# A change to a kernel

A Trainium2 kernel in raw Bass. Each change is traced through the code before it is run; then its result is given, and at the end why.

## The inputs

From the reference program:

~~~python
kernel_name = 'mk_macaron_d1_jaxref_r8_ac37a9'
_drawn_inputs = setup_inputs
def setup_inputs(seed: int=0):
    np.random.seed(seed)
    _w = jnp.asarray
    def _L0_attn_setup():
        import jax, jax.numpy as jnp
        import numpy as np
        D_MODEL = 128
        NUM_HEADS = 16
        D_K = D_MODEL // NUM_HEADS
        BATCH, SEQ = (2, 256)
        key = jax.random.key(seed)
        k = jax.random.split(key, 5)
        std = np.sqrt(2.0 / (D_MODEL + D_MODEL)).astype(np.float32)
        return {'x': jax.random.normal(k[0], (BATCH, SEQ, D_MODEL), dtype=jnp.float32), 'WQ': jax.random.normal(k[1], (D_MODEL, D_MODEL), dtype=jnp.float32) * std, 'WK': jax.random.normal(k[2], (D_MODEL, D_MODEL), dtype=jnp.float32) * std, 'WV': jax.random.normal(k[3], (D_MODEL, D_MODEL), dtype=jnp.float32) * std, 'WO': jax.random.normal(k[4], (D_MODEL, D_MODEL), dtype=jnp.float32) * std}
    _L0_attn_in = _L0_attn_setup()
    def _L0_ffn_setup():
        import jax, jax.numpy as jnp
        import numpy as np
        B, T, D, H, E, TOPK = (2, 256, 128, 256, 8, 2)
        key = jax.random.key(seed)
        ks = jax.random.split(key, 5)
        s_in = 1.0 / np.sqrt(D)
        s_hid = 1.0 / np.sqrt(H)
        return {'x': jax.random.normal(ks[0], (B, T, D), dtype=jnp.float32), 'gate_w': jax.random.normal(ks[1], (E, D), dtype=jnp.float32) * s_in, 'w1': jax.random.normal(ks[2], (E, H, D), dtype=jnp.float32) * s_in, 'w2': jax.random.normal(ks[3], (E, D, H), dtype=jnp.float32) * s_hid, 'w3': jax.random.normal(ks[4], (E, H, D), dtype=jnp.float32) * s_in}
    _L0_ffn_in = _L0_ffn_setup()
    _d = {'L0_attn_x': _L0_attn_in['x'], 'L0_attn_WQ': _L0_attn_in['WQ'], 'L0_attn_WK': _L0_attn_in['WK'], 'L0_attn_WV': _L0_attn_in['WV'], 'L0_attn_WO': _L0_attn_in['WO'], 'L0_ffn_gate_w': _L0_ffn_in['gate_w'], 'L0_ffn_w1': _L0_ffn_in['w1'], 'L0_ffn_w2': _L0_ffn_in['w2'], 'L0_ffn_w3': _L0_ffn_in['w3']}
    _x0 = _d['L0_attn_x']
    _d['L0_attn_x'] = jax.random.normal(jax.random.fold_in(jax.random.key(seed), 1), (16, 256, 128), dtype=_x0.dtype)
    del _x0
    return _d
def setup_inputs(seed=0):
    import zlib
    import numpy as np
    out = dict(_drawn_inputs(seed))
    spreads = {}
    factors = {}
    for name, (base, spread) in spreads.items():
        noise = np.random.default_rng([zlib.crc32(name.encode()), seed]).standard_normal(out[name].shape)
        drawn = base * np.exp(spread * noise) if base else spread * noise
        out[name] = jnp.asarray(drawn.astype(out[name].dtype))
    for name, factor in factors.items():
        out[name] = (out[name] * factor).astype(out[name].dtype)
    return out
~~~

## The kernel

This version passes the check below. Parts that the changes do not touch are left out, as marked.

~~~python
from contextlib import ExitStack
import numpy as np
import concourse.bass as bass
from concourse import mybir
F32 = mybir.dt.float32
F16 = mybir.dt.float16
BF16 = mybir.dt.bfloat16
I32 = mybir.dt.int32
ALU = mybir.AluOpType
ACT = mybir.ActivationFunctionType
AX = mybir.AxisListType
P = 128
# ... lines 13 to 16 left out
TILES = 4
GTOK = TILES * P
CHUNKS = E * HID // P
LAG = 3
HG = 4
PAIRS = 8
# ... lines 23 to 32 left out
RT = (12, 16, 16, 10)
# ... lines 34 to 46 left out
U_DENSE = (0, E * BLOCKS[0] + sum(NT))
U_END = U_DENSE[1] + E * BLOCKS[1]
T_DENSE = (0, BLOCKS[0])
# ... lines 50 to 54 left out
D_YG = 4
# ... lines 56 to 65 left out
def build_macaron(nc, x_in, w_up1, w_up3, w_down, w_small, out, batches):
# ... lines 67 to 70 left out
    qk_rows = [nc.dram_tensor(f"qk_rows{k}", (P, 4, GTOK), F16, kind="Internal").ap() for k in range(2)]
    sorted_y = [nc.dram_tensor(f"sorted_y{k}", (rows[k], D), F32, kind="Internal").ap() for k in range(SETS)]
    ctx = ExitStack()
    with ctx:
        def sb(name, shape, dt):
            return ctx.enter_context(nc.sbuf_tensor(name, shape, dt))
        def sem(name):
            return ctx.enter_context(nc.semaphore(name))
# ... lines 79 to 101 left out
        before = sb("before", [P, E, E], F32)
# ... lines 103 to 140 left out
        qksplit = sb("qksplit", [P, 2, 4, GTOK], F16)
        zc = sb("zc", [P, 2, 2, PAIRS, GTOK], F16)
# ... lines 143 to 149 left out
        ot = sb("ot", [P, 2, HG, SEQ], F32)
        rden = sb("rden", [P, 2, HEADS], F32)
        on = sb("on", [P, 2, D], F32)
        ob = sb("ob", [P, SEQ], F32)
        wstage = zc[:, :, :, :, :].rearrange("p a b c d -> p (a b c d)").bitcast(F32)[:, 0:12 * 512]\
            .rearrange("p (k n) -> p k n", n=512)
        taken = [0]
        def part_of(n, shape, dt=F16):
            size = n * int(np.prod(shape)) // (1 if dt is F32 else 2)
# ... lines 159 to 161 left out
            if dt is not F32:
# ... lines 163 to 173 left out
        xt_second = qksplit[:, :, :, :].rearrange("p a b c -> p (a b c)")[:, 0:D_XT * 2 * SLOTS]\
# ... lines 175 to 200 left out
        m0_freed = sem("m0_freed")
# ... lines 202 to 246 left out
        exp_done = sem("exp_done")
        pv_done = sem("pv_done")
        o_copied = sem("o_copied")
        m1_ready = sem("m1_ready")
        m1_freed = sem("m1_freed")
        rden_done = sem("rden_done")
        on_done = sem("on_done")
        x_attn = sem("x_attn")
        qk_stored = sem("qk_stored")
        zc_done = [sem("zc_done0"), sem("zc_done1")]
        vaug_set = sem("vaug_set")
        zc_set = sem("zc_set")
        out_done = sem("out_done")
        held = sem("held")
        def hold(eng, what, value):
            eng.wait_ge(what, value)
            eng.sem_inc(held, 1)
        def no_use(eng, use, count):
            if count is m1_freed:
# ... lines 266 to 277 left out
        def m0_use(g, which=0):
            if g < 2 or g == 2 and which < 3:
                return M0_ATT + 4 * g + which
            if g == groups - 1:
                return M0_ATT + (37, 38, 39, 42)[which]
            return M0_ATT + 6 * g - 6 + which + (2 if which == 3 else 0)
# ... lines 284 to 299 left out
        ADD_STEPS = RT[1] // 2
        GATHERS = ([(0, t, k) for t in range(RT[0]) for k in range(2)],
                   [(s, t, k) for s in (2, 3) for t in range(RT[s]) for k in range(2)])
# ... lines 303 to 307 left out
        def add_units(b):
            return [(1, 2 * b + v) for v in (0, 1)]
        def b_ok(b):
            return not isinstance(b, int) or b < batches
        def G_ok(g):
            return not isinstance(g, int) or g < groups
# ... lines 314 to 320 left out
        def m1_use(b):
            return 4 * b - 1
        def max_use(b):
            return m1_use(b) + 2
        M1_TAIL = m1_use(batches)
# ... lines 326 to 331 left out
        FRONT = HG // 2
        @block.sync
        def _(sp):
            xv = x_in.rearrange("(t p) d -> p t d", p=P)
            Xv = X[:, :].rearrange("p (t d) -> p t d", d=D)
            for g in range(groups):
                sp.dma_start(Xv[:, g * TILES:(g + 1) * TILES, :], xv[:, g * TILES:(g + 1) * TILES, :])\
                    .then_inc(x_loaded[g], 16)
                if g == 0:
                    sp.dma_start(wsmall_f[:, :], w_small).then_inc(small_loaded, 16)
            def fill(k):
                sp.dma_start(sorted_x[k].rearrange("(t p) d -> p t d", p=P),
                             zeros[:, :].unsqueeze(1).broadcast_to([P, rows[k] // P, 2 * D])).then_inc(zeroed[k], 16)
            sp.wait_ge(consts, 1)
            fill(0)
            for m in range(4):
                for n, w in enumerate((w_up1, w_up3, w_down)):
                    sp.dma_start(wstage[:, 3 * m + n, :], w[:, m * 512:(m + 1) * 512])\
                        .then_inc(w_loaded[3 * m + n], 16)
            fill(1)
            def blank_values():
                row_of = value_row[:, :, :].rearrange("p a b -> p (a b)")
                sp.dma_start(vaug[:, :, :, :, :].rearrange("p a b c d -> p (a b c d)").rearrange("p (n c) -> p n c", c=2 * D),
                             row_of.unsqueeze(1).broadcast_to([P, 16, 2 * D])).then_inc(vaug_set, 16)
            def blank_keys():
                sp.wait_ge(w_lo, 13)
                for par in range(2):
                    for side, what in ((0, zeros), (1, ones_h)):
                        sp.dma_start(zc[:, par, side].rearrange("p a b -> p (a b)").rearrange("p (n c) -> p n c", c=2 * D),
                                     what[:, :].unsqueeze(1).broadcast_to([P, 16, 2 * D])).then_inc(zc_set, 16)
            sp.wait_ge(consts, 18)
            blank_values()
            blank_keys()
            def load(s, i):
                x, loaded, _ = x_place(s, i)
                if tile_before(s, i) is not None:
                    sp.wait_ge(h3_ready, done(tile_before(s, i)))
                sp.dma_start_transpose(x, sorted_x[s][i * SLOTS:(i + 1) * SLOTS, :]).then_inc(loaded, 16)
            def store(s, i):
                y, _ = y_place(s, i)
# ... lines 372 to 394 stand in the diff
                for a in range(2):
                    r = HALF * (a + 1) - 1
                    sp.dma_start(zc[r:r + 1, (q // 2) % 2, 0, :, e * SEQ:(e + 1) * SEQ],
                                 negmax_t[a:HEADS:2, q % 2, :]).then_inc(m_placed, 16)
            def step(b, q, G):
                fresh = q % 2 == 1 and G_ok(G + 2)
# ... lines 401 to 409 stand in the diff
                        if max(j - D_XT, first_loads(s, i)) == k:
                            if i == 0:
                                sp.wait_ge(scattered[s], 16 * 2 * RT[s])
                            load(s, i)
                    if k >= LAG:
                        store(*tiles[k - LAG])
                    if beside:
                        beside(k)
                for tile in tiles[-LAG:]:
# ... lines 419 to 437 stand in the diff
                    fill(1 + b // 2)
            experts([(s, i) for s in (2, 3) for i in range(NT[s])])
            ov = out.rearrange("(t p) d -> p t d", p=P)
            def finished(t, n):
                sp.dma_start(ov[:, t:t + n, :], Xv[:, t:t + n, :]).then_inc(out_done, 16)
            def dense_finished(m):
                sp.wait_ge(y_added, done(Y_DENSE[1] + E * m + E - 1, D_Y))
                finished(D0[1] + 2 * m, 2)
            def routed_finished(s, t, n):
                sp.wait_ge(x_sum, 2 * (A_TILE[s] + t + n))
# ... lines 448 to 457 left out
            sp.wait_ge(out_done, 16 * 10)
        @block.gpsimd
        def _(pool):
# ... lines 461 to 499 left out
            def layer_norm(n):
                hold(pool, ln_mean, TILES * (n + 1))
                ps.tensor_scalar(var_eps[:, :], meanvar[:, :, 1], EPS, None, ALU.add).then_inc(eps_added, 1)
                pool.wait_ge(eps_added, done(n))
                ps.tensor_tensor(rstd[:, :], var_eps[:, :], minus_half[:, :], ALU.pow).then_inc(rstd_done, 1)
            def route_norm(s, g, buf):
                n = GROUPS * s + g
                hold(pool, r_mean, TILES * (n + 1))
                ps.tensor_scalar(r_var_eps[:, buf, :], r_meanvar[:, buf, :, 1], EPS, None, ALU.add)\
                    .then_inc(r_eps_added, 1)
                if s == 0:
                    ps.tensor_scalar(r_shift[:, buf, :], r_meanvar[:, buf, :, 0], -1.0, None, ALU.mult)\
                        .then_inc(r_shift_made, 1)
                pool.wait_ge(r_eps_added, done(n))
                ps.tensor_tensor(r_rstd[:, buf, :], r_var_eps[:, buf, :], minus_half[:, :], ALU.pow)\
                    .then_inc(r_rstd_done, 1)
                if s == 0:
                    pool.wait_ge(r_rstd_done, done(n))
                    pool.wait_ge(r_shift_made, n + 1)
                    ps.tensor_tensor(r_shift[:, buf, :], r_shift[:, buf, :], r_rstd[:, buf, :], ALU.mult)\
                        .then_inc(r_scaled, 1)
            FREE = 12
            def batch_pace(b, u):
                pool.wait_ge(st_ready, done(PAIRS * b + u))
# ... lines 524 to 528 left out
            def scatter(s, t, pace=None, ks=range(2)):
                if t == 0 and 0 in ks:
                    pool.wait_ge(rows_done, s + 1)
                    pool.wait_ge(xs_lo, GROUPS * (s // SECOND) + -(-(R0[s] + RT[s]) // TILES))
                    pool.wait_ge(zeroed[s], 16)
                for k in ks:
                    if pace is not None:
# ... lines 536 to 540 left out
            def gather(s, t, ks=range(2)):
                if t == 0 and 0 in ks:
                    for y in range(D_IO):
                        pool.wait_ge(y_stored[y], 16 + 16 * stores(s, y))
                a = A_TILE[s] + t
                if a >= D_YG:
                    pool.wait_ge(x_sum, 2 * (a - D_YG + 1))
                for k in ks:
                    ps.indirect_dma_start(
                        out=yg[:, a % D_YG, k, :], out_offset=None, in_=sorted_y[s],
                        in_offset=bass.IndirectOffsetOnAxis(ap=row[:, s, k, t:t + 1], axis=0))\
                        .then_inc(gathered[a % D_YG], 16)
            routing_constants()
            for g in range(GROUPS):
                route_norm(0, g, g)
            for t in range(RT[0]):
                scatter(0, t, first_pace)
            for t in range(RT[1]):
                scatter(1, t, lambda n: first_pace(2 * RT[0] + n))
            masks()
            for d, (s, t, k) in enumerate(GATHERS[0]):
                pool.wait_ge(y_ready, done(gather_unit(0, d), D_HID))
                gather(s, t, [k])
                if d in (14, 20):
                    layer_norm(d // 20)
            def clamp(b, q):
                hold(pool, m_combined, done(b))
# ... lines 568 to 570 left out
            def normalise(n, t):
                if t == 0:
                    pool.wait_ge(rstd_done, done(n))
                ps.tensor_scalar(xn[:, t, :], X[:, (TILES * n + t) * D:(TILES * n + t + 1) * D], meanvar[:, t, 0:1],
                                 rstd[:, t:t + 1], ALU.subtract, ALU.mult).then_inc(xn_done, 1)
            def normalise_rows(g, buf, t):
                if t == 0:
                    pool.wait_ge(r_rstd_done, done(GROUPS + g))
                    pool.wait_ge(xs_lo, GROUPS + g)
                ps.tensor_scalar(r_xn[:, g % 2, t, :], X[:, (TILES * g + t) * D:(TILES * g + t + 1) * D],
                                 r_meanvar[:, buf, t, 0:1], r_rstd[:, buf, t:t + 1], ALU.subtract, ALU.mult)\
                    .then_inc(r_xn_done, 1)
# ... lines 583 to 605 stand in the diff
                            scatter(2, (first + n) // 2, ks=[(first + n) % 2])
            clamp(0, 0)
            sent = 0
            for b in range(batches):
                moments = () if b <= ROUTED else (3, 4, 5, 6, 7) if b == ROUTED + 1 \
                    else (0, 1, 2, 4, 5, 6, 7) if b + 1 < batches else (0, 1, 2, 3, 4, 5)
                step(b, b % 4, b // 2, scores=b + 1 < batches, ln=b // 2 + 2 < groups,
                     gathers=add_units(b) if b < ADD_STEPS else (),
                     route=(routed_in(b), b // 2 % 2) if routed_in(b) is not None else None, scatters=(sent, moments))
                sent += len(moments)
            route_norm(1, GROUPS - 1, GROUPS % 2)
            assert sent == 2 * RT[2]
            for d in range(2 * RT[3]):
                pool.wait_ge(hi_done, done(U_TILE[2] + LAG + 6 * d // 10, D_H))
                scatter(3, d // 2, ks=[d % 2])
            for d, (s, t, k) in enumerate(GATHERS[1]):
                pool.wait_ge(y_ready, done(gather_unit(1, d), D_HID))
                gather(s, t, [k])
        @block.scalar
        def _(act):
# ... lines 626 to 635 left out
            def x_high(use, par):
                act.wait_ge(m0_ready, done(use))
                s_.activation(xh[:, par, :], bank[:, B_M0, :], ACT.Copy).then_inc(m0_hi, 1)
# ... lines 639 to 659 left out
            def transposed(g):
                act.wait_ge(m0_ready, done(m0_route(g)))
                s_.activation(xth[:, 0].rearrange("p a b -> p (a b)"), bank[:, B_M0, :].bitcast(F16),
                              ACT.Copy).then_inc(m0_freed, 1)
# ... lines 664 to 721 left out
            def weight_high(k):
                for n, w in enumerate((w1h, w3h, w2h)):
# ... lines 724 to 739 left out
            def second_gates(n):
                if n == 6:
                    tanh(1, R0[1], RT[1])
            dense(0, U_SECOND, second_gates)
            def q_high(G, par):
                act.wait_ge(m0_ready, done(m0_use(G, 1)))
                s_.activation(qksplit[:, par, 1, :], bank[:, B_M0, :], ACT.Copy, scale=1.0 / WSCALE)\
                    .then_inc(m0_hi, 1)
            def k_high(G, par):
                act.wait_ge(m0_ready, done(m0_use(G, 2)))
                s_.activation(qksplit[:, par, 2, :], bank[:, B_M0, :], ACT.Copy, scale=1.0 / WSCALE)\
                    .then_inc(m0_hi, 1)
            def v_copy(G, par):
                act.wait_ge(m0_ready, done(m0_use(G, 3)))
                s_.activation(vaug[:, par, :, :, 0:DK],
                             bank[:, B_M0, :].rearrange("p (t h d) -> p t h d", t=TILES, d=DK),
                             ACT.Copy, scale=1.0 / WSCALE).then_inc(m0_freed, 1)
            def o_copy(b, q, half):
                act.wait_ge(pv_done, done(4 * b + 2 * half + 1, D_PT))
# ... lines 759 to 769 left out
            def step(b, q, G, prev=True, route=None, ready=None):
                late = route is not None and route < LATE
                for u in range(PAIRS):
                    hg = u // 2
                    if u % 2 == 0:
                        act.wait_ge(pv_done, freed(4 * b + hg))
                    act.wait_ge(st_ready, done(PAIRS * b + u))
                    s_.activation(pt[:, hg, (u % 2) * 768:(u % 2 + 1) * 768].rearrange("p (a n) -> p a n", a=2),
                                  bank[:, B_ST:B_ST + 2, 0:384], ACT.Exp, scale=SM_SCALE).then_inc(exp_done, 1)
                    if u == 0 and prev:
                        o_copy(b - 1, q - 1, 1)
                    if q % 2 == 1 and G_ok(G + 2):
                        if u == 1:
                            x_high(m0_use(G + 2), (q // 2) % 2)
                        if u == 3:
                            q_high(G + 2, (q // 2) % 2)
                        if u == 5:
                            k_high(G + 2, (q // 2) % 2)
                    if u == 2 and ready is not None:
                        transposed(ready)
                    if u == 3 and prev:
                        on_copy(m1_use(b) + 1)
                    if b == ROUTED and u == 7:
                        tanh(2, R0[2], RT[2])
                    if u == 4:
                        if b_ok(b + 1):
                            max_copy(b + 1, q + 1, max_use(b))
                        else:
                            no_use(act, max_use(b), m1_freed)
                        if q % 2 == 1:
                            o_copy(b, q, 0)
                    if u == 5 and q % 2 == 0:
                        o_copy(b, q, 0)
                    if q % 2 == 0 and u == 6 and G_ok(G + 1):
                        v_copy(G + 1, (q // 2 + 1) % 2)
                    if route is not None:
                        if u == (6 if late else 4):
                            rows_high(1, route)
                        if u == 6 and not late:
                            transposed(route)
# ... lines 810 to 851 left out
        def _(dve):
# ... lines 853 to 862 left out
            def ln_stat(n, t, tile):
                v_.bn_stats(stats[:, t, :], x_tile(tile)).then_inc(ln_stats, 1)
            def ln_mean_of(n, t):
                hold(dve, ln_stats, TILES * n + t + 1)
                v_.bn_aggr(meanvar[:, t, :], stats[:, t, :]).then_inc(ln_mean, 1)
            def normalise(n, t, tile):
                if t == 0:
                    dve.wait_ge(rstd_done, done(n))
                v_.tensor_scalar(xn[:, t, :], x_tile(tile), meanvar[:, t, 0:1], rstd[:, t:t + 1],
                                 ALU.subtract, ALU.mult).then_inc(xn_done, 1)
            def x_low(n_hi, use, par):
                dve.wait_ge(m0_hi, done(n_hi))
                v_.tensor_tensor(xl[:, par, :], bank[:, B_M0, :], xh[:, par, :], ALU.subtract)\
                    .then_inc(m0_freed, 1)
            def hi_use(g):
                return 3 * g
            def row_stats(g, buf, tiles):
                for t in tiles:
                    v_.bn_stats(r_stats[:, buf, t, :], x_tile(TILES * g + t)).then_inc(r_stated, 1)
            def row_means(s, g, buf):
                for t in range(TILES):
                    hold(dve, r_stated, TILES * (GROUPS * s + g) + t + 1)
                    v_.bn_aggr(r_meanvar[:, buf, t, :], r_stats[:, buf, t, :]).then_inc(r_mean, 1)
            def normalise_rows(g, buf, tiles=range(TILES)):
                dve.wait_ge(r_rstd_done, done(GROUPS + g))
                dve.wait_ge(xs_lo, GROUPS + g)
                for t in tiles:
                    v_.tensor_scalar(r_xn[:, g % 2, t, :], x_tile(TILES * g + t),
                                     r_meanvar[:, buf, t, 0:1], r_rstd[:, buf, t:t + 1], ALU.subtract, ALU.mult)\
                        .then_inc(r_xn_done, 1)
# ... lines 893 to 901 left out
            def logits(g):
                dve.wait_ge(m0_ready, done(m0_route(g) + 1))
                v_.tensor_copy(logit[:, bass.ds(TILES * g, TILES), :],
                               bank[:, B_M0, 0:TILES * E].rearrange("p (a b) -> p a b", b=E))\
                    .then_inc(m0_freed, 1)
# ... lines 907 to 925 left out
            def second(t0, n, s=None):
# ... lines 927 to 930 left out
                if s is not None:
                    routed = slice(R0[s], R0[s] + RT[s])
                    v_.tensor_tensor(chosen[:, RTMAX - RT[s]:RTMAX, :], hot1[:, routed, :], hot2[:, routed, :],
                                     ALU.add).then_inc(hot_done, 1)
                v_.tensor_tensor(top[:, 4, ts], top[:, 0, ts], top[:, 2, ts], ALU.subtract)\
                    .then_inc(gate_diff, 1)
            def places(s):
# ... lines 938 to 946 left out
                v_.scalar_tensor_tensor(place[:, 0:n, :],
                                        start[:, :].unsqueeze(1).broadcast_to([P, n, E]), float(SLOTS),
                                        bank[:, B_M0, 0:n * E].rearrange("p (a b) -> p a b", b=E),
                                        ALU.mult, ALU.add).then_inc(m0_freed, 1)
            def rows_of_tokens(s):
                n = RT[s]
                dve.wait_ge(m0_freed, M0_SUMS[s] + 1)
# ... lines 954 to 965 left out
            def weights(use, p, t0, n):
# ... lines 967 to 970 left out
                link(v_.tensor_scalar(weight[:, p, 1, ts], top[:, 5, ts], -1.0, -0.25 / WSCALE,
                                      ALU.add, ALU.mult))
            def combine(p):
                n = DT[p]
                ts, cs = slice(D0[p], D0[p] + n), slice(0, n)
                link(v_.tensor_tensor(comb[:, cs, :], hot1[:, ts, :], bc(weight[:, p, 0, ts], n), ALU.mult))
                link(v_.tensor_tensor(score[:, ts, :], hot2[:, ts, :], bc(weight[:, p, 1, ts], n), ALU.mult))
                v_.tensor_tensor(comb[:, cs, :], comb[:, cs, :], score[:, ts, :], ALU.add)\
# ... lines 979 to 992 left out
            def add(s, t):
                a = A_TILE[s] + t
                buf, tile = a % D_YG, R0[s] + t
                dve.wait_ge(gathered[buf], 32 * (a // D_YG + 1))
                for k in range(2):
                    v_.scalar_tensor_tensor(x_tile(tile), yg[:, buf, k, :],
                                            weight[:, s // SECOND, k, tile:tile + 1],
                                            x_tile(tile), ALU.mult, ALU.add).then_inc(x_sum, 1)
                    dve.wait_ge(x_sum, 2 * a + k + 1)
            def weighted_add(p, m, e):
# ... lines 1003 to 1007 left out
                v_.tensor_tensor(tiles, yw[:, k % D_YW, :], tiles, ALU.add).then_inc(y_added, 1)
# ... lines 1009 to 1024 left out
            def weight_low(k):
                cols = slice(k * 512, (k + 1) * 512)
                for n, (hi, lo) in enumerate(((w1h, w1l), (w3h, w3l), (w2h, w2l))):
# ... lines 1028 to 1066 left out
            def second_set(n):
                if n == 1:
                    weight_low(3)
                if n == 3:
                    dve.wait_ge(rg_copied, GROUPS)
                    highest(R0[1], RT[1])
                if n == 4:
                    second(R0[1], RT[1], 1)
# ... lines 1075 to 1080 left out
                if n == 10:
                    weights(1, 0, R0[1], RT[1])
            dense(0, second_set)
            def q_low(G, par):
                dve.wait_ge(m0_hi, done(3 * G + 1))
                v_.scalar_tensor_tensor(qksplit[:, par, 0, :], bank[:, B_M0, :], 1.0 / WSCALE,
                                        qksplit[:, par, 1, :], ALU.mult, ALU.subtract).then_inc(m0_freed, 1)
            def k_low(G, par):
                dve.wait_ge(m0_hi, done(3 * G + 2))
                v_.scalar_tensor_tensor(qksplit[:, par, 3, :], bank[:, B_M0, :], 1.0 / WSCALE,
                                        qksplit[:, par, 2, :], ALU.mult, ALU.subtract).then_inc(m0_freed, 1)
# ... lines 1092 to 1096 left out
            def combine_max(b, q):
                dve.wait_ge(s_reduced, done(PAIRS * b + PAIRS - 1, D_S))
                part = negmax[:, q % 2].rearrange("p h a s -> p s (h a)")
                v_.tensor_tensor(part[:, 1, :], part[:, 1, :], part[:, 2, :], ALU.min).then_inc(m_combined, 1)
# ... lines 1101 to 1103 left out
                v_.reciprocal(rden[:, :, :], view[:, :, :, DK]).then_inc(rden_done, 1)
                dve.wait_ge(rden_done, b)
                v_.tensor_tensor(on[:, :, :].rearrange("p b (h d) -> p b h d", d=DK), view[:, :, :, 0:DK],
                                 rden[:, :, :].unsqueeze(3).broadcast_to([P, 2, HEADS, DK]), ALU.mult)\
                    .then_inc(m1_freed, 1)
            def x_add(b, use):
# ... lines 1110 to 1116 stand in the diff
                    ahead = score_bank(b, q, k)
                    if ahead is not None:
                        row_max(*ahead)
                    if k == 3 and b_ok(b + 1):
                        combine_max(b + 1, q + 1)
                    if prev and k == 1:
                        o_norm(b, m1_use(b))
                    if prev and k == 6:
                        x_add(b, m1_use(b) + 3)
                    if not prev and k == 6:
                        no_use(dve, max_use(b) + 1, m1_freed)
                    if odd and G_ok(G + 2):
                        if k == 2:
                            x_low(hi_use(G + 2), m0_use(G + 2), (q // 2) % 2)
                        if k == 4:
                            q_low(G + 2, (q // 2) % 2)
                        if k == 6:
# ... lines 1134 to 1143 stand in the diff
                                dve.wait_ge(m1_freed, m1_use(b))
                                row_stats(route, buf, range(TILES))
                            row_means(1, route, buf)
                        if route >= BY_POOL:
                            if k == (3 if late else 2):
                                normalise_rows(route, buf, range(2))
                            if k == (5 if late else 3):
                                normalise_rows(route, buf, range(2, TILES))
                        if k == (7 if late else 5):
                            rows_low(1, route)
                        if k == 7 and not late:
                            logits(route)
                    if not odd and 0 < b <= 2 * LATE:
                        if k == 5:
                            dve.wait_ge(m1_freed, m1_use(b))
                            row_stats(b // 2 - 1, buf, range(2))
                        if k == 7:
                            dve.wait_ge(m1_freed, m1_use(b) + 4)
                            row_stats(b // 2 - 1, buf, range(2, TILES))
                    if b == ROUTED:
                        if k == 4:
                            dve.wait_ge(m0_freed, m0_route(3) + 2)
                            highest(R0[2], RT[2])
                        if k == 5:
                            second(R0[2], RT[2], 2)
                    if b == ROUTED + 1:
                        if k == 0:
                            places(2)
                        if k == 1:
                            rows_of_tokens(2)
                        if k == 6:
                            tile_experts(2)
# ... lines 1176 to 1189 stand in the diff
                for t in range(TILES):
                    ln_mean_of(g, t)
            def paced_adds(p, unit):
                for d, (s, t, k) in enumerate(GATHERS[p]):
                    if k == 1 and (p or t < EARLY) and unit == gather_unit(p, d) + LAG:
                        add(s, t)
            def first_groups(unit):
# ... lines 1197 to 1201 left out
                if slot == first + 1:
                    for t in range(TILES):
                        normalise(0, t, t)
                if slot == first + 2:
                    x_low(hi_use(0), m0_use(0), 0)
# ... lines 1207 to 1211 left out
                if slot == first + 5:
                    for t in range(TILES):
                        normalise(1, t, TILES + t)
                if slot == first + 6:
                    x_low(hi_use(1), m0_use(1), 1)
# ... lines 1217 to 1221 left out
            for k in range(PAIRS):
                row_max(0, 0, k, score_banks(k))
                if k in (2, 3, 4, 5):
                    add(0, EARLY + k - 2)
            combine_max(0, 0)
            for k in range(AHEAD):
# ... lines 1228 to 1235 stand in the diff
            o_norm(batches, M1_TAIL)
            second(R0[3], RT[3], 3)
            product(U_SECOND)
            product(U_SECOND + 1)
            low_part(U_SECOND)
# ... lines 1241 to 1245 left out
            def last_group(unit):
# ... lines 1247 to 1250 left out
                if slot == 4:
                    normalise_rows(GROUPS - 1, GROUPS % 2)
                if slot == 5:
                    tile_experts(3)
                    weights(3, 1, R0[3], RT[3])
# ... lines 1256 to 1259 left out
                if slot == 10:
                    dve.wait_ge(m0_freed, m0_route(GROUPS - 1) + 2)
# ... lines 1262 to 1272 left out
        def _(pe):
# ... lines 1274 to 1276 left out
            def x_transpose(n, use):
                pe.wait_ge(xn_done, TILES * (n + 1))
                if not isinstance(use, int) or use > 0:
                    pe.wait_ge(m0_freed, use)
# ... lines 1281 to 1295 left out
            def gates(into, buf):
                gate = slice(4 * D, 4 * D + E)
                for t in range(TILES):
                    xh_, xl_ = xth[:, buf, 0, t * P:(t + 1) * P], xth[:, buf, 1, t * P:(t + 1) * P]
# ... lines 1300 to 1315 left out
            def transpose_rows(g, halves=range(2)):
                if 0 in halves:
                    pe.wait_ge(xs_hi, GROUPS + g + 1)
                    pe.wait_ge(m0_freed, m0_route(g))
# ... lines 1320 to 1324 left out
            def gate(g):
                pe.wait_ge(m0_freed, m0_route(g) + 1)
                gates(bank[:, B_M0, :], 0).then_inc(m0_ready, 1)
            def sums(s):
                n = RT[s]
                pe.wait_ge(hot_done, s + 1)
                if s > 0:
                    pe.wait_ge(m0_freed, M0_SUMS[s])
# ... lines 1333 to 1363 left out
            def dense_up(p, m, e, between=None):
                n, par = U_DENSE[p] + E * m + e, (T_DENSE[p] + m) % 2
# ... lines 1366 to 1368 left out
                for ready, read, b0, wh, wl in ((h1_ready, silu_done, B_H1, w1h, w1l),
# ... lines 1370 to 1375 left out
                    last.then_inc(ready, 1)
                    if between is not None and ready is h1_ready:
                        between()
            def tile_up(s, i, between=None):
# ... lines 1380 to 1382 left out
                for ready, read, b0, wh, wl in ((h1_ready, silu_done, B_H1, w1h, w1l),
# ... lines 1384 to 1389 left out
                    last.then_inc(ready, 1)
# ... lines 1391 to 1471 left out
            WQ, WK, WV, WO = (slice(k * D, (k + 1) * D) for k in range(4))
            def project(G, par, which):
                use = m0_use(G, 1 + which)
                pe.wait_ge(m0_freed, use)
                if which < 2:
                    w = (WQ, WK)[which]
                    last = split_product(bank[:, B_M0, :], wsh[:, w], wsl[:, w], xh[:, par, :], xl[:, par, :])
                else:
                    for t in range(TILES):
                        toks = slice(t * P, (t + 1) * P)
                        last = split_product(bank[:, B_M0, toks], xh[:, par, toks], xl[:, par, toks],
                                             wsh[:, WV], wsl[:, WV])
                last.then_inc(m0_ready, 1)
            def side(a):
                return slice(HALF * a, HALF * (a + 1))
            def score_products(b, q, u, G_z=None, b0=B_S, spare=0):
                par, e = (q // 2) % 2, q % 2
                if G_z is not None and u % 4 == 0:
                    pe.wait_ge(zc_done[u // 4], 96 * (G_z + 1))
                if not spare or PAIRS * b + u > spare:
                    pe.wait_ge(s_reduced, freed(PAIRS * b + u) - spare)
                for qb in range(2):
                    q0 = e * SEQ + qb * P
                    for a in range(2):
                        rows = slice(HALF * a, HALF * (a + 1) - 1)
                        for g in range(2):
                            t_.matmul(bank[side(g), b0 + a, qb * P:(qb + 1) * P + qb * P],
                                      zc[rows, par, 0, u, q0 + HALF * g:q0 + HALF * (g + 1)],
                                      zc[rows, par, 1, u, e * SEQ:q0 + P],
# ... lines 1501 to 1503 left out
            def one(a):
                return ident_b[side(a), side(a)]
            def score_masks(b0=B_S):
                for a in range(2):
                    t_.matmul(causal_ends(bank[side(0), b0 + a, 0:384]), one(a), causal[side(a), :, HALF * a:HALF * a + P],
                              start=False, stop=True, skip_group_check=True)
                    last = t_.matmul(causal_ends(bank[side(1), b0 + a, 0:384])[:, :, HALF:P], one(a),
                                     causal[side(a), :, HALF * a:HALF * (a + 1)], start=False, stop=True, skip_group_check=True)
                last.then_inc(s_ready, 1)
            def score_t_products(b, q, u):
                par, e = (q // 2) % 2, q % 2
# ... lines 1515 to 1517 left out
                for kb in range(2):
                    k0 = e * SEQ + kb * P
                    for a in range(2):
                        for g in range(2):
                            t_.matmul(bank[side(g), B_ST + a, kb * SEQ:SEQ + kb * P],
                                      zc[side(a), par, 1, u, k0 + HALF * g:k0 + HALF * (g + 1)],
                                      zc[side(a), par, 0, u, k0:(e + 1) * SEQ],
                                      start=kb == 0, stop=False, skip_group_check=True)
            def score_t_masks():
                for a in range(2):
                    t_.matmul(causal_ends(bank[side(0), B_ST + a, 0:384])[:, :, 0:HALF], one(a),
                              causal_t[side(a), :, HALF * (a + 1):HALF * a + P], start=False, stop=True, skip_group_check=True)
                    last = t_.matmul(causal_ends(bank[side(1), B_ST + a, 0:384]), one(a), causal_t[side(a), :, HALF * a:HALF * a + P],
# ... lines 1531 to 1540 left out
            def values(b, q, hg):
                v = 4 * b + hg
                par, e = (q // 2) % 2, q % 2
# ... lines 1544 to 1547 left out
                buf = pt[:, hg]
                for j in range(4):
                    t_.matmul(bank[32 * j:32 * j + 32, B_O, c0:c0 + SEQ], vaug[:, par, 2 * e, 4 * hg + j, :],
                              buf[:, 384 * j:384 * j + SEQ], start=True, stop=False, skip_group_check=True)
                for j in range(4):
                    last = t_.matmul(bank[32 * j:32 * j + 32, B_O, c0 + P:c0 + SEQ],
                                     vaug[:, par, 2 * e + 1, 4 * hg + j, :],
                                     buf[:, 384 * j + SEQ:384 * (j + 1)], start=False, stop=True,
                                     skip_group_check=True)
                last.then_inc(pv_done, 1)
            def o_back(b, q, use, hgs):
                if 0 in hgs:
                    pe.wait_ge(o_copied, done(2 * (b - 1), D_O))
                    pe.wait_ge(m1_freed, use)
                if HG - 1 in hgs:
                    pe.wait_ge(o_copied, done(2 * (b - 1) + 1, D_O))
                for hg in hgs:
                    for qb in range(2):
                        last = t_.transpose(bank[:, B_Y[qb], hg * P:(hg + 1) * P],
                                            ot[:, (q - 1) % 2, hg, qb * P:(qb + 1) * P], ident[:, :])
                if HG - 1 in hgs:
                    last.then_inc(m1_ready, 1)
# ... lines 1570 to 1574 left out
            def o_project(use):
                pe.wait_ge(m1_freed, use)
                for qb in range(2):
                    toks = slice(qb * P, (qb + 1) * P)
                    last = t_.matmul(bank[:, B_M1, toks], ob[:, toks], wsmall_f[:, WO], start=True, stop=True)
                last.then_inc(m1_ready, 1)
            def step(b, q, G, prev=True, route=None, ready=None):
                par = (q // 2 + 1) % 2
                odd = q % 2 == 1
                fresh = odd and G_ok(G + 2)
                late = route is not None and route < LATE
                for u in range(PAIRS):
                    ahead = score_bank(b, q, u)
                    if ahead is not None:
                        score_products(*ahead, G + 1 if ahead[1] % 2 == 0 else None)
                        score_masks()
                    score_t_products(b, q, u)
                    score_t_masks()
# ... lines 1593 to 1604 stand in the diff
                        if prev:
                            o_transpose(m1_use(b) + 1)
                        if ready is not None:
                            gate(ready)
                    if u == 4:
                        if b_ok(b + 1):
# ... lines 1611 to 1616 left out
                    if u == 5:
                        if fresh:
                            project(G + 2, (q // 2) % 2, 1)
                        if prev:
                            o_project(m1_use(b) + 3)
# ... lines 1622 to 1624 left out
                        if not odd and G_ok(G + 1):
                            project(G + 1, par, 2)
                    if u in (5, 6) and route is not None and not late:
                        transpose_rows(route, [u - 5])
                    if u == 7:
                        if route is not None and not late:
                            gate(route)
                        o_back(b + 1, q + 1, m1_use(b + 1), range(FRONT))
# ... lines 1633 to 1639 left out
            def first_groups(slot):
                first = NT[1] - 6
                if slot == first:
                    x_transpose(0, m0_use(0))
                if first < slot <= first + 3:
                    project(0, 0, slot - first - 1)
                if slot == first + 4:
                    x_transpose(1, m0_use(1))
# ... lines 1648 to 1661 left out
            for b in range(batches):
                step(b, b % 4, b // 2, prev=b > 0, route=routed_in(b), ready=finished_in(b))
            values(batches - 1, 3, 3)
            o_back(batches, 0, M1_TAIL, range(FRONT, HG))
# ... lines 1666 to 1684 left out
def kernel(L0_attn_x, L0_attn_WQ, L0_attn_WK, L0_attn_WV, L0_attn_WO, L0_ffn_gate_w, L0_ffn_w1,
# ... lines 1686 to 1696 left out
    arrays = dict(zip(_INS, (np.ascontiguousarray(a) for a in (x.reshape(-1, D), w1, w3, w2, small))))
# ... lines 1698 to 1703 left out
~~~

## The check

Each version is built for the chip and then run in the instruction-level simulator with its race detector on. The run must end, and the outputs must be finite and agree with the reference within bounds. A version can fail by a data race, a semaphore race, a deadlock, NaN or inf, wrong values, a read of memory that it has not written, or a refusal by the build. The simulator fills memory that was never written with NaN and refuses most reads of bytes that still belong to an earlier tile.

## Change 1, to the kernel above

~~~diff
--- before.py
+++ after.py
@@ -372,23 +372,22 @@
                 sp.wait_ge(y_copied, done(Y_TILE[s] + i, D_Y))
                 sp.dma_start(sorted_y[s][i * SLOTS:(i + 1) * SLOTS, :].rearrange("(u p) d -> p u d", p=P), yb[:, y])\
                     .then_inc(y_stored[y], 16)
-            def keep_products(g, par):
-                hold(sp, m0_freed, m0_use(g, 2) + 1)
+            def keep_products(g, par, which):
+                hold(sp, m0_freed, m0_use(g, 1 + which) + 1)
                 for half in range(2):
                     if not isinstance(g, int) or g > 1:
-                        hold(sp, zc_done[half], 48 * (g - 1))
-                sp.dma_start(qk_rows[par], qksplit[:, par]).then_inc(qk_stored, 16)
-            def stack(g, par, half):
-                hold(sp, qk_stored, 16 * (g + 1))
+                        hold(sp, zc_done[half], 96 * (g - 1))
+                comps = slice(2 * which, 2 * which + 2)
+                sp.dma_start(qk_rows[par][:, comps, :], qksplit[:, par, comps]).then_inc(qk_stored, 16)
+            def stack(g, par, half, side):
+                hold(sp, qk_stored, 16 * (2 * g + side + 1))
                 if not isinstance(g, int) or g > 1:
                     hold(sp, st_ready, done(PAIRS * (2 * g - 3) + 4 * half + 3))
                 src = qk_rows[par].rearrange("(h i) c t -> i c h t", i=2 * DK)
                 pairs = slice(4 * half, 4 * half + 4)
-                for r, parts in enumerate((slice(1, 3), slice(1, 4, 2), slice(0, 3, 2))):
-                    for side in range(2):
-                        part = (parts.start, (parts.start + (parts.step or 1)))[side]
-                        sp.dma_start(zc[r:P:8, par, side, pairs, :], src[:, part, pairs, :])\
-                            .then_inc(zc_done[half], 16)
+                for r, part in enumerate(((1, 1, 0), (2, 3, 2))[side]):
+                    sp.dma_start(zc[r:P:8, par, side, pairs, :], src[:, part, pairs, :])\
+                        .then_inc(zc_done[half], 16)
             def place_max(b, q):
                 hold(sp, m1_freed, (max_use(b - 1) + 1) if not isinstance(b, int) or b > 0 else 1)
                 e = q % 2
@@ -401,9 +400,12 @@
                 if b_ok(b + 1):
                     place_max(b + 1, q + 1)
                 if fresh:
-                    keep_products(G + 2, (q // 2) % 2)
-                    for half in range(2):
-                        stack(G + 2, (q // 2) % 2, half)
+                    keep_products(G + 2, (q // 2) % 2, 0)
+                    stack(G + 2, (q // 2) % 2, 0, 0)
+                    keep_products(G + 2, (q // 2) % 2, 1)
+                    stack(G + 2, (q // 2) % 2, 0, 1)
+                    for side in range(2):
+                        stack(G + 2, (q // 2) % 2, 1, side)
             def experts(tiles, beside=None, first_loads=lambda s, i: -D_XT):
                 for k in range(-D_XT, len(tiles)):
                     for j, (s, i) in enumerate(tiles):
@@ -419,19 +421,23 @@
                     store(*tile)
             def first_groups(k):
                 if k == Y_SECOND - LAG - 1:
-                    keep_products(0, 0)
+                    for which in range(2):
+                        keep_products(0, 0, which)
                 if k == Y_SECOND - LAG:
                     sp.wait_ge(consts, CONSTS)
                     sp.wait_ge(zc_set, 64)
                     for half in range(2):
-                        stack(0, 0, half)
+                        for side in range(2):
+                            stack(0, 0, half, side)
             def second_set(s, i):
                 return Y_TILE[s] - 2 + i // 3 if s > 0 else -D_XT
             experts([(s, i) for s in range(SECOND) for i in range(NT[s])], first_groups, second_set)
-            keep_products(1, 1)
+            for which in range(2):
+                keep_products(1, 1, which)
             place_max(0, 0)
             for half in range(2):
-                stack(1, 1, half)
+                for side in range(2):
+                    stack(1, 1, half, side)
             for b in range(batches):
                 step(b, b % 4, b // 2)
                 if b in (2, 4):
@@ -583,23 +589,32 @@
             def step(b, q, G, scores=True, ln=True, gathers=(), route=None, scatters=(None, ())):
                 first, moments = scatters
                 own = route is not None and route[0] < BY_POOL
+                fresh = q % 2 == 0 and ln
                 for slot in range(PAIRS):
+                    if gathers and slot % 2 == 0:
+                        batch_pace(b, slot)
+                        gather(*gathers[slot // 4], [slot // 2 % 2])
+                    if slot == 0 and fresh:
+                        layer_norm(G + 2)
+                    if slot == 0 and route is not None:
+                        route_norm(1, *route)
+                    if slot == 2:
+                        if fresh:
+                            normalise(G + 2, 0)
+                            normalise(G + 2, 1)
+                        if own:
+                            normalise_rows(*route, 0)
                     if slot == 3 and scores:
                         clamp(b + 1, q + 1)
-                    if slot == 3 and q % 2 == 0 and ln:
-                        layer_norm(G + 2)
-                        for t in range(TILES):
-                            normalise(G + 2, t)
-                    if slot == 2 and own:
-                        normalise_rows(*route, 0)
                     if slot == 3 and own:
-                        for t in range(1, TILES):
-                            normalise_rows(*route, t)
-                    if gathers and slot in (0, 1, 4, 5):
-                        batch_pace(b, slot)
-                        gather(*gathers[slot // 4], [slot % 2])
-                    if slot == 1 and route is not None:
-                        route_norm(1, *route)
+                        normalise_rows(*route, 1)
+                    if slot == 4:
+                        if fresh:
+                            normalise(G + 2, 2)
+                            normalise(G + 2, 3)
+                        if own:
+                            normalise_rows(*route, 2)
+                            normalise_rows(*route, 3)
                     for n, u in enumerate(moments):
                         if u == slot:
                             batch_pace(b, u)
@@ -1110,7 +1125,7 @@
                 dve.wait_ge(m1_ready, done(use))
                 v_.tensor_tensor(x_tile(2 * (b - 1), 2), bank[:, B_M1, 0:2 * D], x_tile(2 * (b - 1), 2), ALU.add)\
                     .then_inc(m1_freed, 1)
-            def step(b, q, G, prev=True, adds=(None, None), route=None, ready=None, buf=None):
+            def step(b, q, G, prev=True, adds=(), route=None, ready=None, buf=None):
                 odd = q % 2 == 1
                 late = route is not None and route < LATE
                 for k in range(PAIRS):
@@ -1134,10 +1149,9 @@
                             k_low(G + 2, (q // 2) % 2)
                     if k == 4 and ready is not None:
                         logits(ready)
-                    if k == (3 if odd else 4) and adds[0]:
-                        add(*adds[0])
-                    if k == (5 if odd else 6) and adds[1]:
-                        add(*adds[1])
+                    for moment, (s, t) in zip((2, 3, 4, 6), adds):
+                        if k == moment and 0 <= t < RT[s]:
+                            add(s, t)
                     if route is not None:
                         if k == 0:
                             if not late:
@@ -1176,14 +1190,15 @@
                         if k == 7:
                             weights(2, 1, R0[2], RT[2])
                     if not odd and G_ok(G + 2):
-                        n = G + 2
-                        tile = TILES * (G + 2)
-                        if k in (0, 2):
-                            for t in range(k, k + 2):
-                                ln_stat(n, t, tile + t)
-                        if k in (3, 4):
-                            for t in range(2 * (k - 3), 2 * (k - 2)):
-                                ln_mean_of(n, t)
+                        if k == 0 and not prev:
+                            for t in range(TILES):
+                                ln_stat(G + 2, t, TILES * (G + 2) + t)
+                        if k == (0 if prev else 1):
+                            for t in range(TILES):
+                                ln_mean_of(G + 2, t)
+                    if odd and G_ok(G + 3) and k in (3, 5):
+                        for t in range(k - 3, k - 1):
+                            ln_stat(G + 3, t, TILES * (G + 3) + t)
             def attention_norm(g):
                 for t in range(TILES):
                     ln_stat(g, t, TILES * g + t)
@@ -1228,8 +1243,7 @@
                 row_max(1, 1, k, score_banks(k))
             for b in range(batches):
                 step(b, b % 4, b // 2, prev=b > 0,
-                     adds=(add_units(b - 1)[1] if 0 < b <= ADD_STEPS else None,
-                           add_units(b)[0] if b < ADD_STEPS else None),
+                     adds=[(1, 2 * b - 3 + v) for v in range(4)] if b % 2 == 0 else (),
                      route=routed_in(b), ready=finished_in(b), buf=b // 2 % 2)
             dve.wait_ge(m0_freed, m0_route(GROUPS - 2) + 2)
             highest(R0[3], RT[3])
@@ -1593,12 +1607,12 @@
                     if u == 0 and prev:
                         values(b - 1, q - 1, 3)
                     if u == 1:
-                        if prev:
-                            o_back(b, q, m1_use(b), range(FRONT, HG))
                         if fresh:
                             x_transpose(G + 2, m0_use(G + 2))
                         if ready is not None:
                             transpose_rows(ready)
+                        if prev:
+                            o_back(b, q, m1_use(b), range(FRONT, HG))
                     if u == 3:
                         if fresh:
                             project(G + 2, (q // 2) % 2, 0)
~~~

### Trace

1. The hunks in order.
 - SP `keep_products`/`stack`: one store per group becomes two (components 0:2, then 2:4). Touches `qksplit`, DRAM `qk_rows`, `zc`, `qk_stored`, `zc_done`; the `zc_done` bound goes from 48 to 96.
 - SP `step`: store Q, stack half 0 side 0, store K, stack half 0 side 1, then half 1.
 - SP prologue: groups 0 and 1 issue both stores, then all four stacks.
 - Pool `step`: gathers move to slots 0, 2, 4, 6; `layer_norm` and `route_norm` move to slot 0; normalisation is spread over slots 2 to 4.
 - DVE `step`: up to four adds in even steps; `ln_stat` for the next even step moves into odd steps; means at k=0.
 - PE `step`: `o_back` moves after the transposes at u=1.

2. Component map. Before, the slices (1,3), (1,4,2), (0,3,2) gave side 0 parts 1, 1, 0 and side 1 parts 2, 3, 2. The new `((1, 1, 0), (2, 3, 2))[side]` is the same. Side 0 reads only components 0 and 1, side 1 only 2 and 3, so each side needs only its own store. Each half still gets 6 DMAs of 16, that is 96 per group, which matches `zc_done[u // 4], 96 * (G_z + 1)`. Closed.

3. Source readiness. Store 0 holds `m0_use(g,1)+1` on `m0_freed`, which is the count after `q_low`. `q_low` itself waits for `q_high` through `m0_hi`, so components 0 and 1 are complete. Store 1 holds `m0_use(g,2)+1`, the count after `k_low`. The new `96 * (g - 1)` for g=2 is 96, exactly group 0's total and the full count for the earlier readers of `qk_rows[0]`. Closed.

4. `qk_stored` in the loop, g=G+2. Every earlier group contributes 32, so the base is 32g, and it was fully waited for by the earlier side 1 stacks. Store 0 is issued; `stack(g, par, 0, 0)` holds 16(2g+1). Only then is store 1 issued, and side 1 holds 16(2g+2). One store is in flight at a time. For g=2 the waits are 80 and 96 from a base of 64. Could SP block the later K store for good? Stack half 0 holds `st_ready` for step 2g-3 = 2G+1, pair 3, the current step. PE reaches that without needing K. Closed for the loop.

5. `qk_stored` for group 0. `for which in range(2): keep_products(0, 0, which)` issues both stores. The second waits only for `m0_freed`, which DVE raises, and nothing there observes the first store's completion. Later `stack(0, 0, 0, 0)` does `hold(sp, qk_stored, 16 * (2 * g + side + 1))` = 16, with up to 32 increments outstanding. Does anything between witness store 0? In the printed lines `qk_stored` is waited on only in `stack`; the `consts` and `zc_set` waits concern other DMAs, and tile loads and stores wait on other semaphores. So the threshold 16 can be met by store 0, by store 1, or by a mixture.

6. Does sharing the SP queue order them? The Trainium skill's page on DMA says completion is not FIFO per issuing engine. It also warns that two DMAs in flight on one semaphore can satisfy an intermediate threshold before the first has fully landed. Each store's source and destination have 128 partitions outermost, so its 16 increments may come from 16 engines that finish independently. The suspicion stands: after this wait, side 0 can read `qk_rows[0]` components 0 and 1 before they land.

7. Group 1 repeats it. Its base is 32, since `stack(0,0,*,1)` held 32. Both stores are issued, then `place_max(0, 0)`, then `stack(1, 1, 0, 0)` holds 48 while the total may become 64. `place_max` waits on `m1_freed`, which descends from group 0's scores and not from group 1's stores. The same ambiguity remains. Before the change there was one store per group, and the wait was for all increments issued.

8. Is a similar partial wait closed elsewhere? `zc_done` gets group 1's increments while PE waits for 96, but `place_max(0, 0)` sits before `stack(1,...)`, and `m1_freed` comes after batch 0's scores, which already met 96 on both halves. That case is ordered; `qk_stored` has no such witness. Weight loads and x loads use separate semaphores per DMA, so they do not meet this hazard.

9. Pool gathers. Slots 0, 2, 4, 6 map to (unit 0, k 0), (0, 1), (1, 0), (1, 1); all are covered. Adds in even b cover t=2b-3..2b: b=0 gives t=0 at k=6; b=2 gives 1..4; b=4 gives 5..8; b=6 gives 9..12; b=8 gives 13..15, with 16 excluded. Every t in 0..15 is added once. With `D_YG = 4`, gather t=5 at b=2 slot 4 needs add t=1, done at b=2 k=2, whose data were gathered at b=0. Gather t=4 at slots 0 and 2 needs add t=0 and feeds the add at k=6. Gather 8 at b=4 needs add 4 from b=2. No cycle.

10. Do early `ln_stat` reads see finished X? `R0` is left out. If set 1 began at tile 12, the passing version would have taken group 3's statistics at b=2 k=2, before t=3 was added at k=4, so that start is excluded. With a start at 16, group 4 is read at b=3 and needs t=0..3, added by b=2; group 5 at b=5 needs t up to 7, added by b=4; group 7 at b=9 needs t up to 15, added by b=8. The value of `R0[1]` stays unseen, but this consistent placement shows no fault.

11. Statistics and norm. b=0 takes four `ln_stat` at k=0 and means at k=1; later even steps take means at k=0 from the preceding odd step. `ln_mean_of` holds `ln_stats`. Pool's `layer_norm(G + 2)` at slot 0 holds `TILES*(n+1)`, raised by DVE without needing Pool's `clamp` of that step. `meanvar` is next rewritten two steps later, after `xn_done` has fed PE's transpose and DVE's `x_low` has waited on the resulting chain. Closed.

12. PE order. `x_transpose(G + 2)` waits for `xn_done` from the preceding even step, and `transpose_rows(ready)` waits on `xs_hi` and `m0_freed`. `o_back` waits on `o_copied` from ACT's u=0 and on `m1_freed`. None of the shown producers of the first two needs this `o_back`. The M0 use order is unchanged. `route_norm` at slot 0 depends on partly omitted DVE lines; the printed part shows no cycle.

13. Weighing. The loop's stores are safe one at a time; the prologue's pairs are not. The first fault met is SP's wait for 16 on `qk_stored` with two unordered stores outstanding, repeated at 48 for group 1. It is a semaphore ambiguity first; the unordered read of `qk_rows` follows from it. The ambiguity lies in the ordering on every schedule, although the values may be right when the first store happens to land first. The forecast is a semaphore race, with the remaining doubt in whether the checker treats two same-queue stores as ordered.

Verdict before the run: it fails with a semaphore race (chance of passing: 21 in 100).

### Result

The version failed with a semaphore race.

~~~text
SemaphoreRace: SP (I-246) waits for semaphore $208 qk_stored >= 16, which can be met by SP (I-237) (incremented it to 16) and also by SP (I-240) (incremented it to 32): on hardware the wait may pass after either.
~~~

## Trying a fix

Step 5 found it: I-237 and I-240 are group 0's two stores, issued before `stack(0, 0, 0, 0)` waits for 16; step 7 gives group 1's like wait for 48. Both prologue groups must wait for both stores; the loop's single outstanding stores may keep `side`.

~~~diff
--- before.py
+++ after.py
@@ -381,5 +381,6 @@
                 sp.dma_start(qk_rows[par][:, comps, :], qksplit[:, par, comps]).then_inc(qk_stored, 16)
             def stack(g, par, half, side):
-                hold(sp, qk_stored, 16 * (2 * g + side + 1))
+                stores_due = side + 1 if not isinstance(g, int) or g > 1 else 2
+                hold(sp, qk_stored, 16 * (2 * g + stores_due))
                 if not isinstance(g, int) or g > 1:
                     hold(sp, st_ready, done(PAIRS * (2 * g - 3) + 4 * half + 3))
~~~

Group 0 now waits for 32 and group 1 for 64, each the full total issued by then, so no mixture can meet them. From group 2 on, SP issues the K store only after its wait for Q. No semaphore or count is added, and both stores already precede the stacks, so no cycle appears. The remaining risk is a hidden second fault in the moved adds, statistics or Pool work, whose left-out lines cannot be checked. Chance of passing: 79 in 100.

The patched version passed the check.

The run bears out the cause and the waits of 32 and 64 in the simulator; the patched version was not run on a chip. The patch cures the fault but adds more order than needed: in the prologue side 0, which reads components 0 and 1, now also waits for the store of components 2 and 3. The try's "must" is too strong: a wait for the first store before the second is issued, as in the loop, or a semaphore for each store would also do. The loop keeps its split waits. No run tested the other hunks one by one.

## Why change 1 failed

An increment that a wait for at least a count did not count races with it when it is ordered neither after the wait nor after the increments that the wait counted, and the wait can also be met with it in place of some of those. The second store is issued before the wait for 16, and nothing orders its increments after the first store's. Before the change each group had one store, and its wait covered every increment issued so far. By the Trainium skill's DMA page a chip could be harmed: `zc` could be filled from `qk_rows` before the first store lands (not run).

The trace in hindsight. Steps 5 and 6 decided it, and their conclusion holds. One detail of step 5 is unsupported: it says that the `consts` wait concerns other DMAs, but the printed lines do not show what raises `consts`, and the counts of 1 and 18 waited for elsewhere are not multiples of 16, as full DMA completions would give. The step needs only that the wait on `consts` does not show the first store complete, which the result bears out.

Step 12 is false in one detail: the moved call passes `range(FRONT, HG)`, that is 2 and 3, so `if 0 in hgs` skips the wait on `m1_freed`, and this `o_back` waits only on `o_copied`; the verdict does not rest on it. Group 1's repeat in step 7 follows from the code, but no run reported it alone; the patched version mends that wait too. Step 10 rested on the left-out `R0`, and step 12 partly on omitted DVE lines. The result settles the doubt in step 13: the checker does not treat the two stores on one queue as ordered. The patched version keeps the other hunks and passes, which supports the conclusions of steps 8 to 12 for the simulator.

To carry over. When one DMA is split into two on the same semaphore, check at every call site, prologue included, whether both can be outstanding before a wait for the first one's count; if so, wait there for the full count of both, issue the second only after the wait for the first, as the loop does, or give each its own semaphore.
